# A change to a kernel

A Trainium2 kernel in raw Bass for eight cores. Each change is traced through the code before it is run; then its result is given, and at the end why.

## The inputs

From the reference program:

~~~python
kernel_name = 'mk_seq_postln_d1_jaxref_1024_683f3a'
def setup_inputs(seed: int = 0):
    np.random.seed(seed)
    _w = jnp.asarray
    def _L0_attn_setup():
        import jax, jax.numpy as jnp
        import numpy as np
        DIM = 1024
        NUM_HEADS = 16
        NUM_KV_HEADS = 2
        HEAD_DIM = DIM // NUM_HEADS
        REPEATS = NUM_HEADS // NUM_KV_HEADS
        WINDOW = 256
        HALF = WINDOW // 2
        BATCH, SEQ = (2, 2048)
        key = jax.random.key(seed)
        ks = jax.random.split(key, 9)
        sc = 1.0 / np.sqrt(DIM)
        return {'x': jax.random.normal(ks[0], (BATCH, SEQ, DIM), jnp.float32), 'Wq': jax.random.normal(ks[1], (DIM, NUM_HEADS * HEAD_DIM), jnp.float32) * sc, 'bq': jax.random.normal(ks[2], (NUM_HEADS * HEAD_DIM,), jnp.float32) * 0.01, 'Wk': jax.random.normal(ks[3], (DIM, NUM_KV_HEADS * HEAD_DIM), jnp.float32) * sc, 'bk': jax.random.normal(ks[4], (NUM_KV_HEADS * HEAD_DIM,), jnp.float32) * 0.01, 'Wv': jax.random.normal(ks[5], (DIM, NUM_KV_HEADS * HEAD_DIM), jnp.float32) * sc, 'bv': jax.random.normal(ks[6], (NUM_KV_HEADS * HEAD_DIM,), jnp.float32) * 0.01, 'Wo': jax.random.normal(ks[7], (DIM, DIM), jnp.float32) * sc, 'bo': jax.random.normal(ks[8], (DIM,), jnp.float32) * 0.01}
    _L0_attn_in = _L0_attn_setup()
    def _L0_ffn_setup():
        import jax, jax.numpy as jnp
        import numpy as np
        DIM = 1024
        def _reference_tuple_inner(x, W_r, W_k, W_v, mu_r, mu_k):
            B, T, C = x.shape
            x_prev = jnp.concatenate([jnp.zeros((B, 1, C), x.dtype), x[:, :-1, :]], axis=1)
            xr = mu_r * x + (1.0 - mu_r) * x_prev
            xk = mu_k * x + (1.0 - mu_k) * x_prev
            r = jax.nn.sigmoid(jnp.einsum('btc,dc->btd', xr, W_r))
            k = jnp.einsum('btc,dc->btd', xk, W_k)
            k_act = jnp.square(jax.nn.relu(k))
            out = r * jnp.einsum('btc,dc->btd', k_act, W_v)
            new_state = x[:, -1, :]
            return (out, new_state)
        key = jax.random.key(seed)
        ks = jax.random.split(key, 6)
        B, T, C = (8, 2048, DIM)
        x = jax.random.normal(ks[0], (B, T, C), dtype=jnp.float32)
        s = 1.0 / np.sqrt(C)
        W_r = jax.random.uniform(ks[1], (C, C), jnp.float32, -s, s)
        W_k = jax.random.uniform(ks[2], (C, C), jnp.float32, -s, s)
        W_v = jax.random.uniform(ks[3], (C, C), jnp.float32, -s, s)
        mu_r = jax.random.uniform(ks[4], (C,), jnp.float32)
        mu_k = jax.random.uniform(ks[5], (C,), jnp.float32)
        return {'x': x, 'W_r': W_r, 'W_k': W_k, 'W_v': W_v, 'mu_r': mu_r, 'mu_k': mu_k}
    _L0_ffn_in = _L0_ffn_setup()
    _d = {
        "L0_attn_x": _L0_attn_in["x"],
        "L0_attn_Wq": _L0_attn_in["Wq"],
        "L0_attn_bq": _L0_attn_in["bq"],
        "L0_attn_Wk": _L0_attn_in["Wk"],
        "L0_attn_bk": _L0_attn_in["bk"],
        "L0_attn_Wv": _L0_attn_in["Wv"],
        "L0_attn_bv": _L0_attn_in["bv"],
        "L0_attn_Wo": _L0_attn_in["Wo"],
        "L0_attn_bo": _L0_attn_in["bo"],
        "L0_ffn_W_r": _L0_ffn_in["W_r"],
        "L0_ffn_W_k": _L0_ffn_in["W_k"],
        "L0_ffn_W_v": _L0_ffn_in["W_v"],
        "L0_ffn_mu_r": _L0_ffn_in["mu_r"],
        "L0_ffn_mu_k": _L0_ffn_in["mu_k"],
    }
    _x0 = _d["L0_attn_x"]
    _d["L0_attn_x"] = jax.random.normal(jax.random.fold_in(jax.random.key(seed), 1), (4, 4096, 1024), dtype=_x0.dtype)
    del _x0
    return _d
~~~

## The kernel

This version passes the check below. Lines that stand in the diff are not repeated here, as marked.

~~~python
import numpy as np
import concourse.bass as bass
import concourse.mybir as mybir
from concourse.bass_utils import run_bass_kernel_spmd
from contextlib import ExitStack
F32 = mybir.dt.float32
BF16 = mybir.dt.bfloat16
AF = mybir.ActivationFunctionType
ALU = mybir.AluOpType
D = 1024
KC = 8
B_ = 4
# ... lines 13 to 29 stand in the diff
        slot_units[n].append(len(units))
        units.append(u)
# ... lines 32 to 50 stand in the diff
            put(n, ("k", h, u[1]) if u[0] == "k" else (u[0], 2 * h + u[1], u[2]))
    return units, slot_units
UNITS, SLOT = plan_units()
INDEX = {u: k for k, u in enumerate(UNITS)}
BY_ACT = "KVqkr"
ACT_COUNT, DVE_COUNT = [], []
for _u in UNITS:
    ACT_COUNT.append((ACT_COUNT[-1] if ACT_COUNT else 0) + (_u[0] in BY_ACT))
    DVE_COUNT.append((DVE_COUNT[-1] if DVE_COUNT else 0) + (_u[0] not in BY_ACT))
def build_nc():
    nc = bass.Bass("TRN2", target_bir_lowering=False)
    st = ExitStack()
    def dram(name, shape, kind="ExternalInput"):
        return nc.dram_tensor(name, shape, F32, kind=kind)
    def sb(name, shape, dt=BF16):
        return st.enter_context(nc.sbuf_tensor(name, shape, dt))
    def sem(name):
        return st.enter_context(nc.semaphore(name))
    xt_in = [dram("xt%d" % g, [4, 128, 2, XW[g]]) for g in range(5)]
    xres = dram("xres", [NT * 128, D])
    wq_in = dram("wq", [4, 128, KC, 256])
    wk_in = dram("wk", [128, KC, 128])
    wv_in = dram("wv", [128, KC, 128])
    wo_in = dram("wo", [KC, 128, D])
    wr_in = dram("wr", [KC, 128, D])
    wkf_in = dram("wkf", [KC, 128, D])
# ... lines 77 to 83 stand in the diff
    bufq = sb("bufq", [128, KC, D])
    w16k = sb("w16k", [128, KC, 128])
    w16v = sb("w16v", [128, KC, 128])
    w16o = sb("w16o", [128, KC, D])
    w16r = sb("w16r", [128, KC, D])
    w16kf = sb("w16kf", [128, KC, D])
# ... lines 90 to 115 stand in the diff
    psc = st.enter_context(nc.psum_tensor("psc", [128, 4, 512], F32))
# ... lines 117 to 122 stand in the diff
    th = [bufq[:, 4 + 2 * h:6 + 2 * h, :].bitcast(F32).rearrange("p a b -> p (a b)") for h in range(2)]
    bq_s, bk_s, bv_s = cols[:, 0:8], cols[:, 8:9], cols[:, 9:10]
    m_lo, m_hi = cols[:, 10:11], cols[:, 11:12]
    mur_s, muk_s = cols[:, 12:20], cols[:, 20:28]
    d_cols, d_mask, d_ident, d_bo = sem("d_cols"), sem("d_mask"), sem("d_ident"), sem("d_bo")
    d_wk, d_wv, d_wo = sem("d_wk"), sem("d_wv"), sem("d_wo")
    d_wr, d_wkf, d_wvf = sem("d_wr"), sem("d_wkf"), sem("d_wvf")
    d_wq = [sem("d_wq%d" % j) for j in range(4)]
# ... lines 131 to 164 stand in the diff
            bank = u % 3
            if u >= 3:
                if UNITS[u - 3][0] in BY_ACT:
                    e.wait_ge(s_ea, ACT_COUNT[u - 3])
                else:
                    e.wait_ge(s_ed, DVE_COUNT[u - 3])
            if kind in "KV":
                w, w_sem = (w16k, d_wk) if kind == "K" else (w16v, d_wv)
                if kind == "K":
                    e.wait_ge(d_xt[a], 64)
                if a == 0:
                    e.wait_ge(w_sem, 16)
                for kc in range(KC):
                    mm = e.matmul(pm[:, bank, 0:XW[a]], w[:, kc, :], xt[:, a % 2, kc, 0:XW[a]],
                                  start=(kc == 0), stop=(kc == KC - 1))
            elif kind == "q":
                if a == 0 and b % 2 == 0:
                    e.wait_ge(d_wq[b // 2], 16)
                for kc in range(KC):
                    mm = e.matmul(pm[:, bank, 0:QHI[a] - QLO[a]],
                                  bufq[:, kc, 128 * b:128 * b + 128],
                                  xt[:, a % 2, kc, QLO[a]:QHI[a]],
# ... lines 187 to 201 stand in the diff
                    e.wait_ge(s_mix, 8 * a + 8)
                if a == 0 and b == 0:
                    e.wait_ge(d_wkf, 128)
                for j in range(2):
                    dc = 2 * b + j
                    for kc in range(KC):
                        mm = e.matmul(pm[:, bank, 256 * j:256 * j + 256],
                                      w16kf[:, kc, 128 * dc:128 * dc + 128],
                                      xk[a % 2][:, kc, :],
                                      start=(kc == 0), stop=(kc == KC - 1))
            elif kind == "r":
                if a == 0 and b == 0:
                    e.wait_ge(d_wr, 128)
                for kc in range(KC):
                    mm = e.matmul(pm[:, bank, :],
                                  xr[(a // 2) % 2][:, kc, 128 * (a % 2):128 * (a % 2) + 128],
                                  w16r[:, kc, 512 * b:512 * b + 512],
                                  start=(kc == 0), stop=(kc == KC - 1))
            else:
                if a % 2 == 0 and b == 0:
                    e.wait_ge(s_ka, 4 * (a // 2) + 4)
                if a == 0 and b == 0:
                    e.wait_ge(d_wvf, 128)
                for kc in range(KC):
                    mm = e.matmul(pm[:, bank, :],
                                  kact[(a // 2) % 2][:, kc, 128 * (a % 2):128 * (a % 2) + 128],
# ... lines 228 to 248 stand in the diff
        e.wait_ge(d_mask, 16)
# ... lines 250 to 278 stand in the diff
            if kind not in BY_ACT:
                return
            src = pm[:, u % 3, :]
            e.wait_ge(s_mm, u + 1)
# ... lines 283 to 354 stand in the diff
                             bias=st1[:, tau % 2, 9:10]).then_inc(s_y, 1)
            for t in range(2):
                h, f = divmod(n - F0 - 10 - 2 * t, 12)
                if f == 0 and 0 <= h < NH:
                    r = 2 * h + t
# ... lines 360 to 366 stand in the diff
                if f == 0 and 0 <= h < NH:
                    r = 2 * h + t
                    e.wait_ge(s_ln2, r + 1)
                    e.activation(zb[:, r % 2, :], zb[:, r % 2, :], AF.Identity,
# ... lines 371 to 398 stand in the diff
                return
            src = pm[:, u % 3, :]
            e.wait_ge(s_mm, u + 1)
            if kind == "o":
                z = zx[:, a % 2, 512 * b:512 * b + 512]
                if b == 0:
                    e.wait_ge(d_xres[a % 2], 16 * (a // 2 + 1))
                    if a >= 2:
                        e.wait_ge(s_ln1, a - 1)
                e.scalar_tensor_tensor(z, src, 1.0, z, ALU.mult, ALU.add,
                                       accum_out=st1[:, a % 2, b:b + 1]).then_inc(s_ed, 1)
            else:
                e.wait_ge(s_ea, ACT_COUNT[INDEX[("r", a, b)]])
                if a >= 2 and b == 0:
                    e.wait_ge(d_out[a % 2], 16 * (a // 2))
                e.scalar_tensor_tensor(zb[:, a % 2, 512 * b:512 * b + 512],
                                       th[a % 2][:, 512 * b:512 * b + 512], 1.0, src,
                                       ALU.add, ALU.mult).then_inc(s_ed, 1)
                if b == 1:
                    if a >= 2:
                        e.wait_ge(s_ln2, a - 1)
                    e.wait_ge(s_ed, DVE_COUNT[u])
                    e.scalar_tensor_tensor(zb[:, a % 2, :], zb[:, a % 2, :], 0.5,
                                           qy[:, a + 1, :, :].rearrange("p a b -> p (a b)"),
                                           ALU.mult, ALU.add,
                                           accum_out=st2[:, a % 2, 0:1]).then_inc(s_z2, 1)
        def shift_diff(h):
            par = h % 2
            e.wait_ge(d_yT[par], 16 * (2 * (h // 2) + 2 + par))
            if h == 0:
                e.wait_ge(d_yT[1], 16)
                e.wait_ge(s_mm, INDEX[("q", 4, 7)] + 1)
            e.tensor_copy(yT[:, par, :, 15:16], yT[:, 1 - par, :, 271:272]).then_inc(s_pc, 1)
            if h >= 2:
                e.wait_ge(s_mm, INDEX[("r", 2 * (h - 2) + 1, 1)] + 1)
            e.wait_ge(s_pc, h + 1)
            e.tensor_tensor(xr[par][:, :, :], yT[:, par, :, 16:272], yT[:, par, :, 15:271],
                            ALU.subtract).then_inc(s_d, 1)
        def mix(h, c):
            par = h % 2
            if c == 0:
                e.wait_ge(s_d, h + 1)
            e.scalar_tensor_tensor(xk[par][:, c, :], xr[par][:, c, :], muk_s[:, c:c + 1],
# ... lines 442 to 460 stand in the diff
            if 0 <= h < NH and c < 8:
                if c == 0:
                    shift_diff(h)
                mix(h, c)
    def gpsimd(e):
        def x_piece(g, j):
            e.dma_start(xt[:, g % 2, 2 * j:2 * j + 2, 0:XW[g]], xt_in[g].ap()[j]).then_inc(d_xt[g], 16)
        def wq_piece(j):
            e.dma_start(bufq[:, :, 256 * j:256 * j + 256], wq_in.ap()[j]).then_inc(d_wq[j], 16)
        e.dma_start(w16k[:, :, :], wk_in.ap()).then_inc(d_wk, 16)
        for j in range(4):
            x_piece(0, j)
        wq_piece(0)
        e.dma_start(mask[:, :, :], mask_in.ap()).then_inc(d_mask, 16)
        e.dma_start(ident[:, :], ident_in.ap()).then_inc(d_ident, 16)
        e.wait_ge(d_xt[0], 64)
        wq_piece(1)
        e.wait_ge(d_wq[0], 16)
        e.dma_start(w16v[:, :, :], wv_in.ap()).then_inc(d_wv, 16)
        wq_piece(2)
        e.wait_ge(d_wq[1], 16)
        wq_piece(3)
        e.wait_ge(d_wq[2], 16)
        e.dma_start(bo16[:, :], bo_in.ap()).then_inc(d_bo, 16)
        def small(ins, s=s_p):
            nonlocal n_p
            n_p += 1
            ins.then_inc(s, 1)
            e.wait_ge(s_p, n_p)
        n_p = 0
        def layer_norm(stat, two, masked, done):
            total = stat[:, 0:1]
            if two:
                small(e.tensor_tensor(stat[:, 3:4], stat[:, 0:1], stat[:, 1:2], ALU.add))
                total = stat[:, 3:4]
            small(e.tensor_scalar(stat[:, 4:5], total, -1.0 / D, 0.0, ALU.mult, ALU.add))
            small(e.tensor_tensor(stat[:, 5:6], stat[:, 4:5], stat[:, 4:5], ALU.mult))
            small(e.tensor_scalar(stat[:, 6:7], stat[:, 2:3], 1.0 / D, 1e-5, ALU.mult, ALU.add))
            small(e.tensor_tensor(stat[:, 7:8], stat[:, 6:7], stat[:, 5:6], ALU.subtract))
            if masked:
                small(e.tensor_tensor(stat[:, 10:11], stat[:, 7:8], mhalf[:, :], ALU.pow))
                small(e.tensor_tensor(stat[:, 8:9], stat[:, 10:11], m_lo, ALU.mult))
            else:
                small(e.tensor_tensor(stat[:, 8:9], stat[:, 7:8], mhalf[:, :], ALU.pow))
# ... lines 505 to 519 stand in the diff
            if n < 4:
                x_piece(1, n)
            if 4 <= n < 12:
                e.dma_start(w16o[:, n - 4, :], wo_in.ap()[n - 4]).then_inc(d_wo, 16)
            if 12 <= n < 14:
                e.dma_start(zx[:, n - 12, :], xres.ap()[128 * (n - 12):128 * (n - 12) + 128, :]) \
                    .then_inc(d_xres[n - 12], 16)
            if 0 <= piece < 4:
                if piece == 0:
                    e.wait_ge(s_mm, INDEX[("q", 0, 7)] + 1)
                x_piece(2, piece)
            if 4 <= piece < 8:
                if piece == 4:
                    e.wait_ge(s_mm, INDEX[("q", 1, 7)] + 1)
                x_piece(3, piece - 4)
            if 8 <= piece < 16:
                e.dma_start(w16kf[:, piece - 8, :], wkf_in.ap()[piece - 8]).then_inc(d_wkf, 16)
            if 16 <= piece < 20:
                if piece == 16:
                    e.wait_ge(s_mm, INDEX[("q", 2, 7)] + 1)
                x_piece(4, piece - 16)
            if 20 <= piece < 28:
                e.dma_start(w16r[:, piece - 20, :], wr_in.ap()[piece - 20]).then_inc(d_wr, 16)
            if 28 <= piece < 36:
                e.dma_start(w16vf[:, piece - 28, :], wvf_in.ap()[piece - 28]).then_inc(d_wvf, 16)
            for t in range(2):
                h, f = divmod(n - F0 - 11 - 2 * t, 12)
                if f == 0 and 0 <= h < NH:
                    r = 2 * h + t
                    e.wait_ge(s_sq2, r + 1)
                    layer_norm(st2[:, r % 2, :], False, False, s_ln2)
    def sync(e):
# ... lines 552 to 569 stand in the diff
                e.wait_ge(d_yT[par], 16 * before)
# ... lines 571 to 581 stand in the diff
            h, f = divmod(n - F0 + 12, 12)
            if 0 <= h < NH and f in (0, 2):
                par = h % 2
                if h == 0 and f == 0:
                    y_transpose(0, 1, 128, 0)
                if f == 0 and h >= 1:
                    e.wait_ge(s_pc, h)
                y_transpose(2 * h + 1 + f // 2, par, 64 * f, 2 * (h // 2) + par + f // 2)
            for t in range(2):
                h, f = divmod(n - F0 - 13 - 2 * t, 12)
                if f == 0 and 0 <= h < NH:
                    r = 2 * h + t
                    e.wait_ge(s_o, r + 1)
                    if r >= 2:
                        e.wait_ge(d_out[r % 2], 16 * (r // 2))
                    e.dma_start(out.ap()[128 * r:128 * r + 128, :], zb[:, r % 2, :]) \
                        .then_inc(d_out[r % 2], 16)
        e.wait_ge(d_out[0], 16 * NH)
        e.wait_ge(d_out[1], 16 * NH)
    with nc.Block() as block:
        @block.sync
        def _(e):
            sync(e)
        @block.gpsimd
        def _(e):
            gpsimd(e)
        @block.tensor
        def _(e):
            tensor(e)
        @block.scalar
        def _(e):
            scalar(e)
        @block.vector
        def _(e):
            vector(e)
    st.close()
    nc.finalize()
    return nc
_NC_CACHE = None
def _get_nc():
    global _NC_CACHE
    if _NC_CACHE is None:
        _NC_CACHE = build_nc()
    return _NC_CACHE
def _by_chunks(w):
    return np.ascontiguousarray(w.reshape(KC, 128, w.shape[1]))
def _rows_first(w):
    n = w.shape[1]
    return np.ascontiguousarray(w.reshape(KC, 128, n).transpose(1, 0, 2))
def _host_inputs(L0_attn_x, L0_attn_Wq, L0_attn_bq, L0_attn_Wk, L0_attn_bk,
                 L0_attn_Wv, L0_attn_bv, L0_attn_Wo, L0_attn_bo,
                 L0_ffn_W_r, L0_ffn_W_k, L0_ffn_W_v, L0_ffn_mu_r, L0_ffn_mu_k):
    x = np.ascontiguousarray(np.asarray(L0_attn_x, dtype=np.float32))
# ... lines 635 to 642 stand in the diff
        wk=_rows_first(np.asarray(L0_attn_Wk, np.float32)),
        wv=_rows_first(np.asarray(L0_attn_Wv, np.float32)),
        wo=_by_chunks(np.asarray(L0_attn_Wo, np.float32)[order, :]),
        wr=_by_chunks(np.asarray(L0_ffn_W_r, np.float32).T),
        wkf=_by_chunks(np.asarray(L0_ffn_W_k, np.float32).T),
# ... lines 648 to 661 stand in the diff
        xT = np.ascontiguousarray(xp.T).reshape(KC, 128, XC).transpose(1, 0, 2)
        cols = np.zeros((128, 32), dtype=np.float32)
        cols[:, 0:8] = bq
        cols[:, 8] = np.asarray(L0_attn_bk, np.float32)
        cols[:, 9] = np.asarray(L0_attn_bv, np.float32)
        cols[:, 10] = 0.0 if h == 0 else 1.0
        cols[:, 11] = 1.0 if h == 0 else 0.0
        cols[:, 12:20] = np.asarray(L0_ffn_mu_r, np.float32).reshape(8, 128).T
        cols[:, 20:28] = np.asarray(L0_ffn_mu_k, np.float32).reshape(8, 128).T
        m = dict(shared)
# ... lines 672 to 678 stand in the diff
def kernel(**inputs):
    in_maps = _host_inputs(**inputs)
    nc = _get_nc()
    res = run_bass_kernel_spmd(nc, in_maps, core_ids=list(range(8)))
    full = np.empty((B_, S, D), dtype=np.float32)
    for core in range(8):
        b, h = divmod(core, 2)
        full[b, h * T:(h + 1) * T, :] = np.asarray(res.results[core]["out"])
    return full
~~~

## The check

Each version is built for the chip and then run in the instruction-level simulator with its race detector on. The run must end, and the outputs must be finite and agree with the reference within bounds. A version can fail by a data race, a semaphore race, a deadlock, NaN or inf, wrong values, a read of memory that it has not written, or a refusal by the build. The simulator fills memory that was never written with NaN and refuses most reads of bytes that still belong to an earlier tile.

## Change 1, to the kernel above

~~~diff
--- before.py
+++ after.py
@@ -13,17 +13,18 @@
 S = 4096
 T = 2048
 NT = 17
+NB = 33
 NKEY = 19
-XC = NKEY * 128
-NP = 8 * NT
+XC = 192 + T + 128
+NP = 4 * NB
 NH = 8
 F0 = 72
 NSLOT = F0 + 12 * NH + 6
 BIG = 1.0e30
-XW = (512, 512, 512, 512, 384)
+XW = (512, 512, 512, 512, 320)
 QLO = (128, 0, 0, 0, 0)
-QHI = (512, 512, 512, 512, 256)
-GSLOT = (None, 6, 22, 36, 50)
+QHI = (512, 512, 512, 512, 192)
+GSLOT = (None, 7, 22, 36, 50)
 def plan_units():
     units, slot_units = [], {n: [] for n in range(-1, NSLOT)}
     def put(n, u):
@@ -32,19 +33,19 @@
     put(-1, ("K", 0, 0))
     put(-1, ("q", 0, 0))
     put(-1, ("q", 0, 1))
-    todo = {n: [("q", 0, n + 2)] for n in range(6)}
-    todo[1].append(("V", 0, 0))
+    todo = {n: [("q", 0, 2 * n + 2), ("q", 0, 2 * n + 3)] for n in range(3)}
+    todo[3] = [("V", 0, 0)]
     for g in range(1, 5):
-        free = [n for n in range(GSLOT[g], NSLOT) if n < 14 or n % 8 not in (6, 7)]
+        free = [n for n in range(GSLOT[g], NSLOT) if n < 11 or n % 8 not in (3, 4)]
         us = [("K", g, 0), ("V", g, 0)] + [("q", g, dc) for dc in range(8)]
         todo.update({n: [u] for n, u in zip(free, us)})
     ffn = [("k", j) for j in range(4)] + [(a, t, nh) for a in "rv" for t in range(2) for nh in range(2)]
     for n in range(NSLOT):
-        s, i = divmod(n, 8)
         for u in todo.get(n, ()):
             put(n, u)
-        if 1 <= s <= NT and i in (6, 7):
-            put(n, ("o", s - 1, i - 6))
+        tau, i = divmod(n - 11, 8)
+        if 0 <= tau < NT and i in (0, 1):
+            put(n, ("o", tau, i))
         if 0 <= n - F0 < 12 * NH:
             h, f = divmod(n - F0, 12)
             u = ffn[f]
@@ -77,7 +78,7 @@
     wvf_in = dram("wvf", [KC, 128, D])
     cols_in = dram("cols", [128, 32])
     bo_in = dram("bo", [1, D])
-    mask_in = dram("mask", [128, 2, 128])
+    mask_in = dram("mask", [128, 2, 64])
     ident_in = dram("ident", [128, 128])
     out = dram("out", [T, D], "ExternalOutput")
     bufx = sb("bufx", [128, 2, KC, 512])
@@ -90,26 +91,24 @@
     w16vf = sb("w16vf", [128, KC, D])
     qy = sb("qy", [128, NT, 8, 128])
     k16 = sb("k16", [128, XC])
-    vt = sb("vt", [128, 512])
-    v16 = sb("v16", [128, NKEY, 128])
-    p16 = sb("p16", [128, 16, 384])
-    pt = sb("pt", [128, 8, 2, 3, 128])
+    vt = sb("vt", [128, 64 + XC + 64])
+    v16 = sb("v16", [128, 2, NKEY, 128])
+    p16 = sb("p16", [128, 2, 2, 2, 2, 320])
+    pt = sb("pt", [128, 2, 2, 2, 5, 128])
     ao = sb("ao", [128, 2, 8, 128])
     zx = sb("zx", [128, 2, D], F32)
     yT = sb("yT", [128, 2, KC, 272])
-    krelu = sb("krelu", [128, 2, 512])
     zb = sb("zb", [128, 2, D], F32)
-    junk1 = sb("junk1", [128, D])
-    junk2 = sb("junk2", [128, D])
-    mask = sb("mask_s", [128, 2, 128])
+    junk = sb("junk", [128, D])
+    mask = sb("mask_s", [128, 2, 64])
     ident = sb("ident_s", [128, 128])
     bo16 = sb("bo16", [1, D])
-    ones1 = sb("ones1", [1, 128])
+    ones = sb("ones", [1, 128])
     cols = sb("cols_s", [128, 32], F32)
     bkm = sb("bkm", [128, 4], F32)
     nmax = sb("nmax", [128, 4, 2], F32)
-    sall = sb("sall", [128, 2, 16], F32)
-    rall = sb("rall", [128, 2, 16], F32)
+    sall = sb("sall", [128, 2, 8], F32)
+    rall = sb("rall", [128, 2, 8], F32)
     st1 = sb("st1", [128, 2, 12], F32)
     st2 = sb("st2", [128, 2, 12], F32)
     mhalf = sb("mhalf", [128, 1], F32)
@@ -117,6 +116,8 @@
     po = st.enter_context(nc.psum_tensor("po", [128, 512], F32))
     pm = st.enter_context(nc.psum_tensor("pm", [128, 3, 512], F32))
     xt = bufx
+    krelu = vt[:, 0:1024].rearrange("p (a b) -> p a b", b=512)
+    qb = qy[:, :, :, :].rearrange("p t a b -> p (t a b)").rearrange("p (s a b) -> p s a b", a=8, b=64)
     xr = [bufx[:, h, 0:4, :].rearrange("p a (b c) -> p (a b) c", c=256) for h in range(2)]
     xk = [bufx[:, h, 4:8, :].rearrange("p a (b c) -> p (a b) c", c=256) for h in range(2)]
     kact = [bufq[:, 2 * h:2 * h + 2, :].rearrange("p a (b c) -> p (a b) c", c=256) for h in range(2)]
@@ -131,34 +132,38 @@
     d_xt = [sem("d_xt%d" % g) for g in range(5)]
     d_xres = [sem("d_xres%d" % j) for j in range(2)]
     d_out = [sem("d_out%d" % j) for j in range(2)]
-    d_pt = [sem("d_pt%d" % j) for j in range(4)]
+    d_pt = [[sem("d_pt%d%d" % (r, j)) for j in range(2)] for r in range(2)]
     d_vt = sem("d_vt")
     d_yT = [sem("d_yT%d" % j) for j in range(2)]
     s_qk, s_mm, s_av = sem("s_qk"), sem("s_mm"), sem("s_av")
     s_cst, s_mx, s_rc, s_nm = sem("s_cst"), sem("s_mx"), sem("s_rc"), sem("s_nm")
     s_ed, s_z2, s_pc, s_d, s_mix = sem("s_ed"), sem("s_z2"), sem("s_pc"), sem("s_d"), sem("s_mix")
+    s_ka = sem("s_ka")
     s_ex, s_ea, s_ao, s_sq1 = sem("s_ex"), sem("s_ea"), sem("s_ao"), sem("s_sq1")
-    s_y, s_ka, s_sq2, s_o = sem("s_y"), sem("s_ka"), sem("s_sq2"), sem("s_o")
+    s_y, s_sq2, s_o = sem("s_y"), sem("s_sq2"), sem("s_o")
     s_p, s_ln1, s_ln2 = sem("s_p"), sem("s_ln1"), sem("s_ln2")
-    def key_group(tau):
-        return min((tau + 2) // 4, 4)
+    def key_group(b):
+        return min((64 * b + 319) // 512, 4)
+    def value_group(b):
+        return min((b // 2 + 2 + b % 2) // 4, 4)
     def tensor(e):
         def qk(n):
-            tau, i = divmod(n, 8)
-            if i == 0:
-                e.wait_ge(s_ea, ACT_COUNT[INDEX[("K", key_group(tau), 0)]])
-            if tau in (0, 3, 7, 11, 15):
-                e.wait_ge(s_ea, ACT_COUNT[INDEX[("q", (tau + 1) // 4, i)]])
+            b, j = divmod(n, 4)
+            if j == 0:
+                e.wait_ge(s_ea, ACT_COUNT[INDEX[("K", key_group(b), 0)]])
+            if b % 8 == 6 or b == 0:
+                e.wait_ge(s_ea, ACT_COUNT[INDEX[("q", (b + 2) // 8, 2 * j + 1)]])
             if n >= 2:
                 e.wait_ge(s_ex, n - 1)
             for g in range(2):
-                mm = e.matmul(psc[:, 2 * (n % 2) + g, 0:384],
-                              qy[64 * g:64 * g + 64, tau, i, :],
-                              k16[64 * g:64 * g + 64, 128 * tau:128 * tau + 384],
-                              start=True, stop=False)
+                e.matmul(psc[:, 2 * (n % 2) + g, 0:320],
+                         qb[64 * g:64 * g + 64, b + 1, 2 * j:2 * j + 2, :],
+                         k16[64 * g:64 * g + 64, 64 * b:64 * b + 320],
+                         start=True, stop=False)
             for g in range(2):
-                edges = psc[:, 2 * (n % 2) + g, 0:384].rearrange("p (c w) -> p c w", w=128)[:, 0:3:2, :]
-                mm = e.matmul(edges, ident[:, :], mask[:, :, :], start=False, stop=True)
+                edges = psc[:, 2 * (n % 2) + g, 0:320].rearrange("p (c w) -> p c w", w=64)[:, 0:5:4, :]
+                mm = e.matmul(edges, ident[64 * g:64 * g + 64, :], mask[64 * g:64 * g + 64, :, :],
+                              start=False, stop=True)
             mm.then_inc(s_qk, 1)
         def unit(u):
             kind, a, b = UNITS[u]
@@ -187,15 +192,16 @@
                                   start=(kc == 0), stop=(kc == KC - 1))
             elif kind == "o":
                 if b == 0:
-                    e.wait_ge(s_ao, 2 * a + 2)
+                    e.wait_ge(s_ao, 2 * a + 1)
+                if a == 0 and b == 0:
+                    e.wait_ge(s_cst, 1)
                 if a == 0 and b == 0:
                     e.wait_ge(d_wo, 128)
                     e.wait_ge(d_bo, 16)
-                    e.wait_ge(s_cst, 1)
                 for kc in range(KC):
                     e.matmul(pm[:, bank, :], ao[:, a % 2, kc, :], w16o[:, kc, 512 * b:512 * b + 512],
                              start=(kc == 0), stop=False)
-                mm = e.matmul(pm[:, bank, :], ones1[:, :], bo16[:, 512 * b:512 * b + 512],
+                mm = e.matmul(pm[:, bank, :], ones[:, :], bo16[:, 512 * b:512 * b + 512],
                               start=False, stop=True)
             elif kind == "k":
                 if b == 0:
@@ -228,21 +234,23 @@
                                   w16vf[:, kc, 512 * b:512 * b + 512],
                                   start=(kc == 0), stop=(kc == KC - 1))
             mm.then_inc(s_mm, 1)
-        def av(tau, half):
-            e.wait_ge(d_pt[2 * half], 16 * (tau + 1))
-            e.wait_ge(d_pt[2 * half + 1], 16 * (tau + 1))
-            if half == 0:
-                g_last = min((tau + 2) // 4, 4)
-                e.wait_ge(d_vt, 16 * (g_last + 1))
-            if 2 * tau + half >= 1:
-                e.wait_ge(s_ao, 2 * tau + half)
-            for c in range(3):
-                for g in range(2):
-                    mm = e.matmul(po[64 * g:64 * g + 64, :],
-                                  v16[:, tau + c, 64 * g:64 * g + 64],
-                                  pt[:, 4 * half:4 * half + 4, g, c, :],
-                                  start=(c == 0), stop=(c == 2),
-                                  tile_position=(0, 64 * g), skip_group_check=True)
+        def av(b):
+            r, k = b % 2, b // 2
+            e.wait_ge(d_pt[r][0], 16 * (k + 1))
+            e.wait_ge(d_pt[r][1], 16 * (k + 1))
+            e.wait_ge(d_vt, 32 * (value_group(b) + 1))
+            if b >= 1:
+                e.wait_ge(s_ao, b)
+            even = [(0, 64, 2, k + r + 2), (0, 128, 0, k + r), (0, 128, 1, k + r + 1)]
+            odd = [(0, 128, 3, k + 1), (0, 128, 4, k + 2), (64, 128, 2, k)]
+            for kind, parts in enumerate((even, odd)):
+                for m, (lo, hi, c, vc) in enumerate(parts):
+                    for g in range(2):
+                        mm = e.matmul(po[64 * g:64 * g + 64, 256 * kind:256 * kind + 256],
+                                      v16[lo:hi, (b + kind) % 2, vc, 64 * g:64 * g + 64],
+                                      pt[lo:hi, r, :, g, c, :],
+                                      start=(m == 0), stop=(m == 2),
+                                      tile_position=(lo, 64 * g), skip_group_check=True)
             mm.then_inc(s_av, 1)
         for u in SLOT[-1]:
             unit(u)
@@ -250,29 +258,29 @@
         e.wait_ge(d_ident, 16)
         qk(0)
         for n in range(NSLOT):
-            s, i = divmod(n, 8)
+            if n < 3:
+                for u in SLOT[n]:
+                    unit(u)
             if n + 1 < NP:
                 qk(n + 1)
-            for u in SLOT[n]:
-                unit(u)
-            if 1 <= s <= NT and i == 0:
-                av(s - 1, 0)
-            if 1 <= s <= NT and i == 4:
-                av(s - 1, 1)
+            if n >= 3:
+                for u in SLOT[n]:
+                    unit(u)
+            b, i = divmod(n - 8, 4)
+            if 0 <= b < NB and i == 0:
+                av(b)
     def scalar(e):
         e.add_instruction(mybir.InstLoadActFuncSet(
             name=nc.get_next_instruction_name(), act_func_set_id=0, ins=[], outs=[]))
-        def exp_pair(n):
-            tau, i = divmod(n, 8)
+        def exp_step(n):
+            b, j = divmod(n, 4)
             e.wait_ge(s_mx, n + 1)
-            if tau >= 1 and i % 2 == 0:
-                e.wait_ge(d_pt[i // 2], 16 * tau)
-            if tau >= 2 and i in (0, 4):
-                e.wait_ge(s_rc, 2 * (tau - 2) + i // 4 + 1)
+            if b >= 2 and j % 2 == 0:
+                e.wait_ge(d_pt[b % 2][j // 2], 16 * (b // 2))
             for g in range(2):
-                a = e.activation(p16[:, 2 * i + g, :], psc[:, 2 * (n % 2) + g, 0:384], AF.Exp,
+                a = e.activation(p16[:, b % 2, j // 2, g, j % 2, :], psc[:, 2 * (n % 2) + g, 0:320], AF.Exp,
                                  bias=nmax[:, n % 4, g:g + 1],
-                                 accum_out=sall[:, tau % 2, 2 * i + g:2 * i + g + 1])
+                                 accum_out=sall[:, b % 2, 2 * j + g:2 * j + g + 1])
             a.then_inc(s_ex, 1)
         def evac(u):
             kind, a, b = UNITS[u]
@@ -283,72 +291,77 @@
             if kind in "KV":
                 if a == 0 and kind == "K":
                     e.wait_ge(s_cst, 1)
-                if a >= 1 and kind == "V":
-                    e.wait_ge(d_vt, 16 * a)
-                dst = k16[:, 512 * a:512 * a + XW[a]] if kind == "K" else vt[:, 0:XW[a]]
+                if kind == "K":
+                    dst = k16[:, 512 * a:512 * a + XW[a]]
+                else:
+                    dst = vt[:, 64 + 512 * a:64 + 512 * a + XW[a]]
                 bias = bk_s if kind == "K" else bv_s
                 edge = bkm[:, 0:2] if kind == "K" else bkm[:, 2:4]
                 if a == 0:
-                    e.activation(dst[:, 0:256], src[:, 0:256], AF.Identity, bias=edge[:, 0:1])
-                    e.activation(dst[:, 256:512], src[:, 256:512], AF.Identity,
+                    e.activation(dst[:, 0:192], src[:, 0:192], AF.Identity, bias=edge[:, 0:1])
+                    e.activation(dst[:, 192:512], src[:, 192:512], AF.Identity,
                                  bias=bias).then_inc(s_ea, 1)
                 elif a == 4:
-                    e.activation(dst[:, 0:256], src[:, 0:256], AF.Identity, bias=bias)
-                    e.activation(dst[:, 256:384], src[:, 256:384], AF.Identity,
+                    e.activation(dst[:, 0:192], src[:, 0:192], AF.Identity, bias=bias)
+                    e.activation(dst[:, 192:320], src[:, 192:320], AF.Identity,
                                  bias=edge[:, 1:2]).then_inc(s_ea, 1)
                 else:
                     e.activation(dst, src, AF.Identity, bias=bias).then_inc(s_ea, 1)
             elif kind == "q":
                 w = QHI[a] - QLO[a]
-                t0 = (512 * a + QLO[a]) // 128 - 1
-                e.activation(qy[:, t0:t0 + w // 128, b, :],
-                             src[:, 0:w].rearrange("p (t c) -> p t c", c=128),
+                b0 = (512 * a + QLO[a] - 128) // 64
+                e.activation(qb[:, b0 + 1:b0 + 1 + w // 64, b, :],
+                             src[:, 0:w].rearrange("p (t c) -> p t c", c=64),
                              AF.Identity, bias=bq_s[:, b:b + 1]).then_inc(s_ea, 1)
             elif kind == "k":
-                e.activation(krelu[:, (4 * a + b) % 2, :], src, AF.Relu).then_inc(s_ea, 1)
+                if a == 0 and b == 0:
+                    e.wait_ge(d_vt, 32 * 5)
+                if 4 * a + b >= 2:
+                    e.wait_ge(s_ka, 4 * a + b - 1)
+                e.activation(krelu[:, b % 2, :], src, AF.Relu).then_inc(s_ea, 1)
             else:
                 if a >= 2 and b == 0:
                     e.wait_ge(s_ed, DVE_COUNT[INDEX[("v", a - 2, 1)]])
                 e.activation(th[a % 2][:, 512 * b:512 * b + 512], src, AF.Tanh,
                              scale=0.5).then_inc(s_ea, 1)
-        def square(h, j):
-            e.wait_ge(s_ea, ACT_COUNT[INDEX[("k", h, j)]])
-            if h >= 2 and j == 0:
-                e.wait_ge(s_mm, INDEX[("v", 2 * (h - 2) + 1, 1)] + 1)
-            e.activation(kact[h % 2][:, 2 * j:2 * j + 2, :],
-                         krelu[:, (4 * h + j) % 2, :].rearrange("p (a b) -> p a b", b=256),
-                         AF.Square).then_inc(s_ka, 1)
-        def ao_out(tau, half):
-            e.wait_ge(s_av, 2 * tau + half + 1)
+        def ao_out(b):
+            tau, half = divmod(b + 1, 2)
+            e.wait_ge(s_av, b + 1)
             if tau >= 2 and half == 0:
                 e.wait_ge(s_mm, INDEX[("o", tau - 2, 1)] + 1)
-            e.activation(ao[:, tau % 2, 4 * half:4 * half + 4, :],
-                         po[:, :].rearrange("p (a b) -> p a b", b=128),
-                         AF.Copy).then_inc(s_ao, 1)
+            heads = ao[:, tau % 2, :, 64 * half:64 * half + 64] \
+                .rearrange("p (s k a) q -> p k s a q", k=2, a=2)
+            for kind in range(2):
+                a = e.activation(heads[:, kind, :, :, :],
+                                 po[:, 256 * kind:256 * kind + 256].rearrange("p (s a q) -> p s a q", a=2, q=64),
+                                 AF.Copy)
+            a.then_inc(s_ao, 1)
+        def sq1_before(n):
+            return max(0, min(NT, (n - 15) // 8 + 1))
+        def sq2_before(n):
+            return sum(1 for h in range(NH) for t in range(2) if F0 + 10 + 2 * t + 12 * h < n)
         for u in SLOT[-1]:
             evac(u)
         for n in range(NSLOT):
-            s, i = divmod(n, 8)
-            if 1 <= s <= NT and i == 1:
-                ao_out(s - 1, 0)
-            if 1 <= s <= NT and i == 5:
-                ao_out(s - 1, 1)
-            for u in SLOT[n - 1]:
-                if UNITS[u][0] == "k":
-                    square(UNITS[u][1], UNITS[u][2])
+            b, i = divmod(n - 9, 4)
+            if 0 <= b < NB and i == 0:
+                ao_out(b)
             if n < NP:
-                exp_pair(n)
+                exp_step(n)
             for u in SLOT[n]:
                 evac(u)
-            if 2 <= s < NT + 2 and i == 0:
-                tau = s - 2
+            tau, i = divmod(n - 14, 8)
+            if 0 <= tau < NT and i == 0:
                 e.wait_ge(s_ed, DVE_COUNT[INDEX[("o", tau, 1)]])
                 if tau >= 1:
-                    e.wait_ge(s_ln1, tau)
-                e.activation(junk1[:, :], zx[:, tau % 2, :], AF.Square,
+                    e.wait_ge(s_sq1, tau)
+                if sq2_before(n) >= 1:
+                    e.wait_ge(s_sq2, sq2_before(n))
+                if tau >= 2:
+                    e.wait_ge(s_ln1, tau - 1)
+                e.activation(junk[:, :], zx[:, tau % 2, :], AF.Square,
                              accum_out=st1[:, tau % 2, 2:3]).then_inc(s_sq1, 1)
-            if 2 <= s < NT + 2 and i == 2:
-                tau = s - 2
+            if 0 <= tau < NT and i == 2:
                 e.wait_ge(s_ln1, tau + 1)
                 e.activation(qy[:, tau, :, :].rearrange("p a b -> p (a b)"), zx[:, tau % 2, :],
                              AF.Identity, scale=st1[:, tau % 2, 8:9],
@@ -360,7 +373,9 @@
                     e.wait_ge(s_z2, r + 1)
                     if r >= 1:
                         e.wait_ge(s_ln2, r)
-                    e.activation(junk2[:, :], zb[:, r % 2, :], AF.Square,
+                    if sq1_before(n + 1) >= 1:
+                        e.wait_ge(s_sq1, sq1_before(n + 1))
+                    e.activation(junk[:, :], zb[:, r % 2, :], AF.Square,
                                  accum_out=st2[:, r % 2, 2:3]).then_inc(s_sq2, 1)
             for t in range(2):
                 h, f = divmod(n - F0 - 12 - 2 * t, 12)
@@ -371,28 +386,40 @@
                                  scale=st2[:, r % 2, 8:9],
                                  bias=st2[:, r % 2, 9:10]).then_inc(s_o, 1)
     def vector(e):
-        e.memset(ones1[:, :], 1.0)
+        e.memset(ones[:, :], 1.0)
+        e.memset(vt[:, 0:64], 0.0)
+        e.memset(vt[:, 64 + XC:128 + XC], 0.0)
+        e.memset(ao[:, 0, :, 0:64], 0.0)
         e.memset(mhalf[:, :], -0.5)
         e.wait_ge(d_cols, 16)
         e.tensor_tensor(bkm[:, 0:1], bk_s, m_lo, ALU.mult)
         e.tensor_tensor(bkm[:, 1:2], bk_s, m_hi, ALU.mult)
         e.tensor_tensor(bkm[:, 2:3], bv_s, m_lo, ALU.mult)
         e.tensor_tensor(bkm[:, 3:4], bv_s, m_hi, ALU.mult).then_inc(s_cst, 1)
-        def max_pair(n):
+        def max_step(n):
             e.wait_ge(s_qk, n + 1)
-            e.tensor_reduce(nmax[:, n % 4, :], psc[:, 2 * (n % 2):2 * (n % 2) + 2, 0:384],
+            e.tensor_reduce(nmax[:, n % 4, :], psc[:, 2 * (n % 2):2 * (n % 2) + 2, 0:320],
                             mybir.AxisListType.X, ALU.max, negate=True).then_inc(s_mx, 1)
-        def recip(tau, half):
-            e.wait_ge(s_ex, 8 * tau + 4 * half + 4)
-            e.reciprocal(rall[:, tau % 2, 8 * half:8 * half + 8],
-                         sall[:, tau % 2, 8 * half:8 * half + 8]).then_inc(s_rc, 1)
-        def norm(tau, quarter):
-            if quarter % 2 == 0:
-                e.wait_ge(s_rc, 2 * tau + quarter // 2 + 1)
-            for hh in range(4 * quarter, 4 * quarter + 4):
-                t = e.tensor_scalar(p16[:, hh, :], p16[:, hh, :], rall[:, tau % 2, hh:hh + 1],
-                                    None, ALU.mult)
+        def normalise(b, pair):
+            e.wait_ge(s_ex, 4 * b + 2 * pair + 2)
+            e.reciprocal(rall[:, b % 2, 4 * pair:4 * pair + 4],
+                         sall[:, b % 2, 4 * pair:4 * pair + 4]).then_inc(s_rc, 1)
+            e.wait_ge(s_rc, 2 * b + pair + 1)
+            for j in range(2):
+                for g in range(2):
+                    part = p16[:, b % 2, pair, g, j, :]
+                    r = 4 * pair + 2 * j + g
+                    t = e.tensor_scalar(part, part, rall[:, b % 2, r:r + 1], None, ALU.mult)
             t.then_inc(s_nm, 1)
+        def square(u):
+            kind, a, b = UNITS[u]
+            if kind != "k":
+                return
+            e.wait_ge(s_ea, ACT_COUNT[u])
+            if a >= 2 and b == 0:
+                e.wait_ge(s_mm, INDEX[("v", 2 * (a - 2) + 1, 1)] + 1)
+            half = krelu[:, b % 2, :].rearrange("p (a b) -> p a b", b=256)
+            e.tensor_tensor(kact[a % 2][:, 2 * b:2 * b + 2, :], half, half, ALU.mult).then_inc(s_ka, 1)
         def evac(u):
             kind, a, b = UNITS[u]
             if kind in BY_ACT:
@@ -442,19 +469,15 @@
                                    yT[:, par, c, 15:271], ALU.mult, ALU.add)
             e.scalar_tensor_tensor(xr[par][:, c, :], xr[par][:, c, :], mur_s[:, c:c + 1],
                                    yT[:, par, c, 15:271], ALU.mult, ALU.add).then_inc(s_mix, 1)
-        max_pair(0)
+        max_step(0)
         for n in range(NSLOT):
-            s, i = divmod(n, 8)
-            if 1 <= s <= NT and i == 0:
-                recip(s - 1, 1)
-            if s < NT and i == 4:
-                recip(s, 0)
             if n + 1 < NP:
-                max_pair(n + 1)
-            if 1 <= s <= NT and i in (0, 1):
-                norm(s - 1, 2 + i)
-            if s < NT and i in (4, 5):
-                norm(s, i - 4)
+                max_step(n + 1)
+            b, i = divmod(n - 2, 4)
+            if 0 <= b < NB and i in (0, 2):
+                normalise(b, i // 2)
+            for u in SLOT[n - 1]:
+                square(u)
             for u in SLOT[n]:
                 evac(u)
             h, c = divmod(n - F0 + 8, 12)
@@ -505,15 +528,14 @@
             e.tensor_tensor(stat[:, 9:10], stat[:, 4:5], stat[:, 8:9], ALU.mult).then_inc(done, 1)
         e.wait_ge(s_cst, 1)
         for n in range(NSLOT):
-            s, i = divmod(n, 8)
-            if 0 <= s - 2 < NT and i == 1:
-                tau = s - 2
+            tau, i = divmod(n - 15, 8)
+            if 0 <= tau < NT and i == 0:
                 e.wait_ge(s_sq1, tau + 1)
                 layer_norm(st1[:, tau % 2, :], True, tau == 0, s_ln1)
-            if 2 <= s < NT and i == 3:
-                e.wait_ge(s_y, s - 1)
-                e.dma_start(zx[:, s % 2, :], xres.ap()[128 * s:128 * s + 128, :]) \
-                    .then_inc(d_xres[s % 2], 16)
+            if 0 <= tau < NT - 2 and i == 2:
+                e.wait_ge(s_y, tau + 1)
+                e.dma_start(zx[:, tau % 2, :], xres.ap()[128 * (tau + 2):128 * (tau + 3), :]) \
+                    .then_inc(d_xres[tau % 2], 16)
             piece = 2 * ((n - 14) // 3) + (n - 14) % 3 if n >= 14 and (n - 14) % 3 < 2 else -1
             if 1 <= n < 14 or 0 <= piece < 36:
                 e.wait_ge(s_ex, n)
@@ -552,18 +574,24 @@
         e.dma_start(cols[:, :], cols_in.ap()).then_inc(d_cols, 16)
         def v_transpose(g):
             e.wait_ge(s_ea, ACT_COUNT[INDEX[("V", g, 0)]])
-            if g >= 1:
-                e.wait_ge(d_vt, 16 * g)
-            e.dma_start(v16[:, 4 * g:4 * g + XW[g] // 128, :], vt[:, 0:XW[g]],
-                        transpose=True).then_inc(d_vt, 16)
-        def p_transpose(tau, quarter):
-            e.wait_ge(s_nm, 4 * tau + quarter + 1)
-            if tau >= 1:
-                e.wait_ge(s_av, 2 * (tau - 1) + quarter // 2 + 1)
-                e.wait_ge(d_pt[quarter], 16 * tau)
-            e.dma_start(pt[:, 2 * quarter:2 * quarter + 2, :, :, :].rearrange("p a g c q -> p (a g c) q"),
-                        p16[:, 4 * quarter:4 * quarter + 4, :].rearrange("p a (c b) -> p (a c) b", b=128),
-                        transpose=True).then_inc(d_pt[quarter], 16)
+            if g == 0:
+                e.wait_ge(s_cst, 1)
+            else:
+                e.wait_ge(d_vt, 32 * g)
+            chunks = -(-XW[g] // 128)
+            for copy in range(2):
+                e.dma_start(v16[:, copy, 4 * g:4 * g + chunks, :],
+                            vt[:, 512 * g + 64 - 64 * copy:512 * g + 64 - 64 * copy + 128 * chunks],
+                            transpose=True).then_inc(d_vt, 16)
+        def p_transpose(b, pair):
+            r = b % 2
+            e.wait_ge(s_nm, 2 * b + pair + 1)
+            if b >= 2:
+                e.wait_ge(s_av, b - 1)
+                e.wait_ge(d_pt[r][pair], 16 * (b // 2))
+            e.dma_start(pt[:, r, pair, :, :, :].rearrange("p g c q -> p (g c) q"),
+                        p16[:, r, pair, :, :, :].rearrange("p g s w -> p (g s w)"),
+                        transpose=True).then_inc(d_pt[r][pair], 16)
         def y_transpose(tau, par, col, before):
             e.wait_ge(s_y, tau + 1)
             if before >= 1:
@@ -571,11 +599,9 @@
             e.dma_start(yT[:, par, :, 16 + col:144 + col], qy[:, tau, :, :],
                         transpose=True).then_inc(d_yT[par], 16)
         for n in range(NSLOT):
-            s, i = divmod(n, 8)
-            if 1 <= s <= NT and i in (0, 1):
-                p_transpose(s - 1, 2 + i)
-            if s < NT and i in (4, 5):
-                p_transpose(s, i - 4)
+            b, j = divmod(n - 2, 4)
+            if 0 <= b < NB and j in (0, 2):
+                p_transpose(b, j // 2)
             for u in SLOT[n - 1]:
                 if UNITS[u][0] == "V" and n >= 1:
                     v_transpose(UNITS[u][1])
@@ -635,8 +661,8 @@
     heads = np.array([h for i in range(8) for h in (i, 8 + i)])
     order = (heads[:, None] * 64 + np.arange(64)[None, :]).reshape(-1)
     wq = _rows_first(np.asarray(L0_attn_Wq, np.float32)[:, order])
-    r = np.arange(128)[:, None]
-    w = np.arange(128)[None, :]
+    r = np.arange(128)[:, None] % 64
+    w = np.arange(64)[None, :]
     mask = np.stack([np.where(w >= r, 0.0, -BIG), np.where(w < r, 0.0, -BIG)], 1).astype(np.float32)
     shared = dict(
         wq=np.ascontiguousarray(wq.reshape(128, KC, 4, 256).transpose(2, 0, 1, 3)),
@@ -648,14 +674,14 @@
         wvf=_by_chunks(np.asarray(L0_ffn_W_v, np.float32).T),
         bo=np.ascontiguousarray(np.asarray(L0_attn_bo, np.float32).reshape(1, D)),
         mask=mask,
-        ident=np.eye(128, dtype=np.float32),
+        ident=np.tile(np.eye(64, dtype=np.float32), (2, 2)),
     )
     bq = np.asarray(L0_attn_bq, np.float32)[order].reshape(8, 128).T
     in_maps = []
     for core in range(8):
         b, h = divmod(core, 2)
         t0 = h * T
-        lo = t0 - 256
+        lo = t0 - 192
         xp = np.zeros((XC, D), dtype=np.float32)
         s_lo, s_hi = max(lo, 0), min(lo + XC, S)
         xp[s_lo - lo:s_hi - lo, :] = x[b, s_lo:s_hi, :]
@@ -672,7 +698,7 @@
         for g in range(5):
             xg = xT[:, :, 512 * g:512 * g + XW[g]].reshape(128, 4, 2, XW[g])
             m["xt%d" % g] = np.ascontiguousarray(xg.transpose(1, 0, 2, 3))
-        m["xres"] = np.ascontiguousarray(xp[128:128 + NT * 128, :])
+        m["xres"] = np.ascontiguousarray(xp[64:64 + NT * 128, :])
         m["cols"] = cols
         in_maps.append(m)
     return in_maps
~~~

### Trace

1. Hunks in order.
- Constants: `NB = 33` blocks of 64 queries, `XC = 2368`, `NP = 132`, `XW[4] = 320`, `QHI[4] = 192`.
- Plan: q units of group 0 in slots 0 to 2, V0 in slot 3, `("o", tau, i)` at slot 11+8·tau+i.
- Buffers: `mask` 64 wide; `vt` 2496 columns; `v16` two copies; `p16`, `pt` reshaped; one `junk`; `krelu` aliases `vt[:, 0:1024]`; `qb` views `qy`.
- Semaphores: `d_pt` becomes 2×2.
- Tensor: `qk` takes a two-head `qb` operand and masks with 64-row `ident` slices; `o` waits `s_ao`; `av(b)` has six parts into `po`; new loop order.
- Scalar: `exp_step` loses its `s_rc` wait; V evac loses `d_vt`; k evac gains waits; `square` leaves; `ao_out(b)`; `junk` waits.
- Vector: three memsets, `max_step`, `normalise`, `square`.
- GpSimd: layer norm at 15+8·tau, `zx` reload at 17+8·tau.
- Sync: `v_transpose` issues two DMAs, `p_transpose(b, pair)`.
- Host: mask, tiled `ident`, `lo = t0 - 192`, `xres` offset 64.

2. Space. Growth per partition: `vt` +3968, `v16` +4864, `junk` −2048, `krelu` −2048, `p16` −2048, `pt` −2048 bytes, `k16` −128. The net is small.

3. Shapes in `qk`. `qb` has 34 blocks; `b + 1` runs 1 to 33. The stationary operand is 2×64 = 128 contiguous columns. Keys `64*b:64*b+320` end at 2368 for b = 32, equal to `XC`. K evac for a = 4 writes 2048:2368. `edges` selects chunks 0 and 4, matching `mask[.., 2, 64]`. The two g use row tiles 0 and 64 into banks `2*(n%2)+g`, which differ.

4. Row tiles in `av`. Do two row tiles write one bank × quadrant together? `po` is `[128, 512]` fp32, one bank. Issue order for a given b: even m0 (rows 0:64, g0 and g1), m1 and m2 (rows 0:128), odd m0 and m1 (rows 0:128), odd m2 (rows 64:128). For g0, all six write partitions 0:64 of that bank. The Trainium skill, page "PSUM — Partial Sum Buffer", states that different row tiles cannot access one bank at the same time, that software must synchronise them, and that writes from different row tiles of one tiling mode collide. Here tile (0, 64g) with 64 rows and tile (64, 64g) with 64 rows are two row tiles of one mode. Within `av(b)` no semaphore stands between them: only full-row matmuls lie in between. Odd m1 at `tile_position=(0, 64*g)` is followed directly by odd m2 at `(64, 64*g)`, same bank, quadrants and columns 256:512. Across b, `e.wait_ge(s_ao, b)` orders odd m2 of b−1 before even m0 of b. Within b nothing but queue order separates them; matmuls complete in program order, but their execution can overlap. The old `av` used only row position 0. This hazard stays open.

5. Written-bits in `po`. The odd group's `start` clears the bank's bits for its quadrants after the even group's three matmuls, and data is kept. The groups are sequential, so the sums are right.

6. Value indices. Copy 0 chunk vc holds keys 128vc onward; copy 1 starts 64 earlier. With b = 0: the even group (head slot 0, keys 0:320) uses copy 0 with chunks 0, 1 and rows 0:64 of chunk 2, which matches `pt` chunks 0, 1 and the lower half of 2. The odd group uses copy 1: rows 64:128 of vc 0 are keys 0:64, vc 1 is keys 64:192, vc 2 is 192:320. With b = 32, k = 16: the highest vc is 18, below 19; `value_group` = 4, wait `d_vt` 160 = five groups × 32.

7. Reads of `vt` by `v_transpose`. For g = 4, chunks = 3, copy 0 reads 2112:2496; evac writes 2112:2432 and the memset 2432:2496. Copy 1 reads 2048:2432, partly from group 3's evac, earlier on the `s_ea` count. For g = 0, copy 1 reads the memset 0:64 behind `e.wait_ge(s_cst, 1)`, incremented by a later vector instruction in that FIFO. The tail memset is covered by the same wait on sync. Both copies share `d_vt`, but every wait is a multiple of 32 and group g issues only after `32 * g`, so each value is met by one set of increments.

8. `sall` without the `s_rc` wait. `exp_step` for b, even j, waits `d_pt[b%2][j//2]` at `16*(b//2)`; that transpose waited `s_nm`, which follows the reciprocal of block b−2, same pair. The chain covers `sall` and `p16`. `rall` is rewritten after `s_ex`, which sits on the same chain.

9. `qy` reused for y. Tile tau occupies `qb` blocks 2·tau and 2·tau+1, that is b = 2·tau−1 and 2·tau. The y write follows `s_ln1`, `o(tau)`, `s_ao ≥ 2*tau+1`, hence `ao_out(2·tau)` and its `qk`. The q evacs of group a write blocks up to 8a+6, all beyond any tile already overwritten: group 4 finishes near slot 62 on blocks 31 to 33, while y at slot 64 is tile 6.

10. `ao`. `ao_out(b)` writes tile `(b+1)//2`; b = 0 fills half 1 of tile 0, the memset fills half 0, and `o(0, 0)` waits `s_cst`. For b = 32, tile 16 half 1; `o(16)` waits `s_ao` 33 = NB. The overwrite at half 0 waits `s_mm` of `o(tau-2, 1)`; half 1 follows on the same engine after that wait.

11. `junk`. sq1(tau) is at slot 14+8·tau. `sq1_before(n)` = (n−15)//8+1 counts slots below n: n = 15 gives 1. sq2 waits `sq1_before(n+1)`; sq1 waits `s_sq1` and `sq2_before(n)`. sq2(r) after sq2(r−1) is ordered through `s_ln2 ≥ r`. The last sq1 is at slot 142, within NSLOT = 174.

12. `krelu` on `vt`. The first k evac waits `d_vt` 160; later ones wait `s_ka ≥ 4a+b−1`, the square two back on the same half. `square` waits `s_ea` and the `v` unit of a−2.

13. Progress. `qk(1)` needs q(0,3), issued in slot 0 before it under `n < 3`; its evac follows `exp_step(0)`. `qk(3)` needs q(0,7) of slot 2. `qk(16)` needs K1 at slot 7. `qk(24+j)` needs q(1, 2j+1): slots are 9, 10, 13 to 18, so q(1,7) is at slot 18. `av(3)` at slot 20 needs group 1, V at slot 8. `av(b)` is at 8+4b after transposes at 4b+2 and 4b+4; `ao_out` is at 9+4b; `o(tau)` at 11+8·tau follows `ao_out(2·tau)` at 9+8·tau. No cycle appears.

14. Weighing. Counts, indices and first writes close. The open item is step 4: matmuls from different row tile positions write the same bank and quadrants of `po` with no semaphore between them, on every call of `av`, first at slot 8. A lesser possibility is a build refusal of the three-dimensional stationary operand or of the two-dimensional transpose source; the printed lines do not show a violation. The forecast is a PSUM bank conflict reported as a data race in `av(0)`.

Verdict before the run: it fails with a data race (chance of passing: 36 in 100).

### Result

The version failed with a data race.

~~~text
PsumBankConflict: PSUM bank conflict (core 0): PE WRITE(po) and the earlier PE WRITE(po) both use PSUM bank 4, partitions 0-31, and nothing orders them: the earlier instruction is PE instruction #137 and engine PE is only synchronized with PE instructions through #112. PSUM collision: two Tensor Engine matmuls from different row tiles (stationary operands at SBUF partitions 0 and 64, tiling mode 64x64) write the same PSUM bank quadrant (partitions 0-63 and 0-63) without ordering. The PE array runs different row tiles of one tiling mode concurrently; on trn2 this is NRT error 1004 (PSUM_COLLISION) at 4 or more fp32 columns per matmul and silently wrong sums at 1-2 columns.
Prior Instruction I-1186 :  PE Matmult out=[dt.float32@po_set:[[512, 64], [1, 256]]] in=[dt.bfloat16@pt_set+256:[[5120, 64], [1280, 2], [1, 128]], dt.bfloat16@v16_set+256:[[4864, 64], [1, 64]]] start_tensor_calc=True stop_tensor_calc=False tile_size=(64, 64) tile_position=(0, 0) 
Current Instruction I-1196 :  PE Matmult out=[dt.float32@po_set+256:[[512, 64], [1, 256]]] in=[dt.bfloat16@pt_set+327936:[[5120, 64], [1280, 2], [1, 128]], dt.bfloat16@v16_set+313728:[[4864, 64], [1, 64]]] start_tensor_calc=False stop_tensor_calc=True tile_size=(64, 64) tile_position=(64, 0) 
~~~

## Trying a fix

Step 4 found it: I-1186 is the even group's part `(0, 64, 2, k + r + 2)` at (0, 0), I-1196 the odd group's `(64, 128, 2, k)` at (64, 0), both in bank 4. A repair can make the second wait for the first's completion; another `s_av` increment would shift its counts, so a separate semaphore serves.

~~~diff
--- before.py
+++ after.py
@@ -139,5 +139,5 @@
     s_cst, s_mx, s_rc, s_nm = sem("s_cst"), sem("s_mx"), sem("s_rc"), sem("s_nm")
     s_ed, s_z2, s_pc, s_d, s_mix = sem("s_ed"), sem("s_z2"), sem("s_pc"), sem("s_d"), sem("s_mix")
-    s_ka = sem("s_ka")
+    s_ka, s_row = sem("s_ka"), sem("s_row")
     s_ex, s_ea, s_ao, s_sq1 = sem("s_ex"), sem("s_ea"), sem("s_ao"), sem("s_sq1")
     s_y, s_sq2, s_o = sem("s_y"), sem("s_sq2"), sem("s_o")
@@ -246,4 +246,6 @@
             for kind, parts in enumerate((even, odd)):
                 for m, (lo, hi, c, vc) in enumerate(parts):
+                    if lo == 64:
+                        e.wait_ge(s_row, b + 1)
                     for g in range(2):
                         mm = e.matmul(po[64 * g:64 * g + 64, 256 * kind:256 * kind + 256],
@@ -252,4 +254,6 @@
                                       start=(m == 0), stop=(m == 2),
                                       tile_position=(lo, 64 * g), skip_group_check=True)
+                    if hi == 64:
+                        mm.then_inc(s_row, 1)
             mm.then_inc(s_av, 1)
         for u in SLOT[-1]:
~~~

Each `av(b)` raises `s_row` once, on the g = 1 matmul of the upper row tile, behind g = 0 in order. The wait for `b + 1` precedes the lower tile, so both pairs are ordered; `s_ao` orders the next block. The wait needs only an earlier matmul, so it cannot deadlock. One semaphore is added. `qk` keeps its row tiles in separate banks. A fault after slot 8 could still show, but the indices and counts recounted there close. Chance of passing: 86 in 100.

The patched version passed the check.

The run confirms the repair under the check, though the patched version was not run on a chip. The patch cures the named pair: `e.wait_ge(s_row, b + 1)` holds the rows 64:128 matmuls until the rows 0:64 ones of the same `av(b)` are complete. It keeps all of change 1, at the cost of one semaphore and any overlap of those two parts. The other printed row-tile pair, in `qk`, writes separate banks and needs no mending.

## Why change 1 failed

The deciding rule stands in the message and in the Trainium skill, page "PSUM — Partial Sum Buffer": row tiles of one tiling mode must not write one bank × quadrant unsynchronised, and separate columns do not help. Before the change, `av` kept row position 0 throughout, in `tile_position=(0, 64 * g)`.

On a chip such writes, when they overlap, raise error 1004 at 256 columns. Nine matmuls lie between these two, so an actual overlap there is not run and not settled.

The trace in hindsight. The forecast of the trace was right, and step 4 decided it. Step 4 also raised odd m1 directly followed by odd m2; the patched version puts a wait between them, but that wait counts only the even group's first part, so this pair keeps queue order alone. Odd m1 spans 128 rows, so it is not one of the 64-row tiles that the message names. The check accepts it, which settles nothing about the chip. The build refusal feared in step 14 did not occur: the patched version keeps both operands. Step 13's order of evac and `exp_step(0)` and step 9's y write rest on printed lines; the transposes' chunk layout in step 6 was assumed, and the patched version's pass bears it out.

To carry over. When a change splits a contraction into partial-row matmuls with different row `tile_position`, list every such matmul by PSUM bank × quadrant. Writes from different row tiles of one tiling mode into the same bank × quadrant need a completion wait or an explicit drain between them, or separate banks, even at disjoint columns and with other matmuls between them.
